# A change to a kernel

A Trainium2 kernel in Tile for eight cores. Each change is traced through the code before it is run; then its result is given, and at the end why.

## The inputs

From the reference program:

~~~python
kernel_name = 'mk_decoder_postln_d1_seqx_r8_1b6bd1'
~~~

The reference program's inputs, by name, type and shape, before any split over the cores:

~~~text
x: bfloat16 [4, 256, 256]
ctx_2048: bfloat16 [4, 1601, 256]
L0_attn_q_wei: bfloat16 [256, 256]
L0_attn_k_wei: bfloat16 [256, 256]
L0_attn_v_wei: bfloat16 [256, 256]
L0_attn_out_wei: bfloat16 [256, 256]
L0_xattn_wq: bfloat16 [256, 256]
L0_xattn_bq: bfloat16 [256]
L0_xattn_wkv: bfloat16 [512, 256]
L0_xattn_bkv: bfloat16 [512]
L0_xattn_wp: bfloat16 [256, 256]
L0_xattn_bp: bfloat16 [256]
L0_ffn_W1: bfloat16 [8, 256, 512]
L0_ffn_b1: bfloat16 [8, 512]
L0_ffn_W2: bfloat16 [8, 512, 512]
L0_ffn_b2: bfloat16 [8, 512]
L0_ffn_W3: bfloat16 [8, 512, 256]
L0_ffn_b3: bfloat16 [8, 256]
L0_ffn_Wg: bfloat16 [256, 8]
L0_ffn_bg: bfloat16 [8]
~~~

## The kernel

This version passes the check below.

~~~python
import concourse.bass as bass
import concourse.tile as tile
from concourse import mybir
F32 = mybir.dt.float32
BF = mybir.dt.bfloat16
I8 = mybir.dt.int8
ACTF = mybir.ActivationFunctionType
OP = mybir.AluOpType
AX = mybir.AxisListType
NKT = 13
NKEY = 1601
NEG = -66504.0
EPS = 1e-5
def input_shard_spec():
    return {
        "x": (("core_a", "core_b"), None, None),
        "ctx_2048": (("core_a", "core_b"), None, None),
    }
def kernel(tc, ins, outs):
    nc = tc.nc
    with tc.sbuf_pool(name="const", bufs=1) as cp, tc.sbuf_pool(name="work", bufs=1) as wk, \
            tc.sbuf_pool(name="rot", bufs=6) as rot, tc.psum_pool(name="ps", bufs=1) as ps:
        _body(tc, nc, ins, outs[0], cp, wk, rot, ps)
def _body(tc, nc, ins, out, cp, wk, rot, pspool):
    ET = mybir.EngineType
    uid = [0]
    def P(name, bank, n=1, dt=F32):
        uid[0] += 1
        return pspool.tile([128, n * (512 if dt == F32 else 1024)], dt, name=f"{name}{uid[0]}", offset=bank * 2048)
    mm = nc.tensor.matmul
    V = nc.vector
    S = nc.scalar
    G = nc.gpsimd
    x = ins["x"]
    ctx = ins["ctx_2048"]
    LNEXP = "natural_log_exp_and_others"
    def W(name, shape, dt=BF):
        return wk.tile(shape, dt, name=name)
    def C(name, shape, dt=BF):
        return cp.tile(shape, dt, name=name)
    def wsrc(name):
        return ins[name].rearrange("(c p) n -> p c n", p=128)
    man = tc.manual_schedule(engines={ET.PE, ET.Activation, ET.DVE, ET.Pool, ET.SP})
    with man:
        x_all = C("x_all", [128, 2, 256])
        kw, qw, vw = (C(n, [128, 2, 256]) for n in ("kw", "qw", "vw"))
        wkv = C("wkv", [128, 4, 256])
        ctx_s = C("ctx_s", [128, NKT, 256])
        ow, wq, wp = (C(n, [128, 2, 256]) for n in ("ow", "wq", "wp"))
        nc.sync.dma_start(out=x_all[:], in_=x[0].rearrange("(t p) d -> p t d", p=128))
        S.dma_start(out=qw[:], in_=wsrc("L0_attn_q_wei"))
        nc.sync.dma_start(out=kw[:], in_=wsrc("L0_attn_k_wei"))
        S.dma_start(out=vw[:], in_=wsrc("L0_attn_v_wei"))
        S.preload_act_table_set(LNEXP)
        nc.sync.dma_start(out=wkv[:], in_=wsrc("L0_xattn_wkv"))
        def ctx_load(a, b):
            nc.sync.dma_start(out=ctx_s[:, a:b, :], in_=ctx[0, a * 128:b * 128, :].rearrange("(k p) d -> p k d", p=128))
        ctx_load(0, 4)
        nc.sync.dma_start(out=wq[:], in_=wsrc("L0_xattn_wq"))
        nc.sync.dma_start(out=ow[:], in_=wsrc("L0_attn_out_wei"))
        ctx_load(4, 8)
        ctx_load(8, 12)
        nc.sync.dma_start(out=ctx_s[0:65, 12, :], in_=ctx[0, 1536:1601, :])
        nc.sync.dma_start(out=wp[:], in_=wsrc("L0_xattn_wp"))
        ident = C("ident", [128, 128])
        junk = C("junk", [128, 128])
        hmc = C("hmc", [128, 4])
        hm4 = C("hm4", [128, 4, 128])
        tri = C("tri", [128, 128])
        selx = C("selx", [128, 2, 128])
        vS = W("vS", [128, 2, 16, 17])
        V2 = W("V2", [128, NKT, 16, 17])
        pT0 = W("pT0", [128, 2, 2, 4, 2, 64])
        pT1 = W("pT1", [128, 2, 2, 4, 2, 64])
        b1p = C("b1p", [128, 4, 128])
        b2r = C("b2r", [32, 128])
        b2T = C("b2T", [128, 4, 2, 4])
        b3p = C("b3p", [128, 256])
        ones = C("ones", [128, 128])
        combp = C("combp", [128, 128])
        ust = C("ust", [128, 128])
        e8 = C("e8", [128, 8, 64])
        eps_t = C("eps_t", [128, 1], F32)
        V.memset(junk[:], 0.0)
        V.memset(ident[:], 1.0)
        V.memset(hmc[:], 1.0)
        V.memset(tri[:], 0.0)
        V.memset(ust[:], 1.0)
        V.memset(eps_t[:], EPS)
        V.memset(vS[:, :, :, 16:17], 1.0)
        V.memset(selx[:], 0.0)
        V.memset(pT1[:, :, :, :, 0, :], 0.0)
        V.memset(V2[:, :, :, 16:17], 1.0)
        V.memset(ones[:], 1.0)
        tpid = nc.tensor.partition_id()
        thalf = nc.tensor.snap(tpid % 2)
        G.affine_select(out=ident[:], in_=ident[:], pattern=[[-1, 128]], compare_op=OP.is_equal, fill=0.0,
                        base=0, channel_multiplier=1)
        for b0 in (0, 64):
            G.affine_select(out=hmc[b0:b0 + 64], in_=hmc[b0:b0 + 64], pattern=[[-16, 4]], compare_op=OP.is_ge, fill=0.0,
                            base=0, channel_multiplier=1)
            G.affine_select(out=hmc[b0:b0 + 64], in_=hmc[b0:b0 + 64], pattern=[[16, 4]], compare_op=OP.is_ge, fill=0.0,
                            base=15, channel_multiplier=-1)
        V.tensor_copy(out=hm4[:], in_=hmc[:].unsqueeze(2).to_broadcast([128, 4, 128]))
        G.affine_select(out=tri[:], in_=tri[:], pattern=[[1, 128]], compare_op=OP.is_ge, fill=NEG,
                        base=0, channel_multiplier=-1)
        ppid = G.partition_id()
        phalf = G.snap(ppid % 2)
        mk = C("mk", [128, 64])
        G.tensor_copy(out=mk[:], in_=tri[:, bass.ds(phalf * 64, 64)])
        for t in range(2):
            G.tensor_copy(out=selx[:, t, t * 64:t * 64 + 64], in_=ident[:, bass.ds(phalf * 64, 64)])
        bq = C("bq", [128, 2])
        bv = C("bv", [128, 256])
        bp = C("bp", [128, 256])
        bg = C("bg", [128, 8])
        wg = C("wg", [128, 2, 8])
        G.dma_start(out=bq[:], in_=ins["L0_xattn_bq"].rearrange("(c p) -> p c", p=128))
        G.dma_start(out=bv[:], in_=ins["L0_xattn_bkv"][None, 256:512].to_broadcast([128, 256]))
        G.dma_start(out=bp[:], in_=ins["L0_xattn_bp"][None, :].to_broadcast([128, 256]))
        G.dma_start(out=bg[:], in_=ins["L0_ffn_bg"][None, :].to_broadcast([128, 8]))
        G.dma_start(out=wg[:], in_=ins["L0_ffn_Wg"].rearrange("(c p) n -> p c n", p=128))
        G.affine_select(out=ust[:], in_=ust[:], pattern=[[1, 128]], compare_op=OP.is_gt, fill=0.0,
                        base=0, channel_multiplier=-1)
        iota1 = C("iota1", [128, 64])
        G.iota(iota1[:], pattern=[[1, 64]], base=1, channel_multiplier=0, allow_small_or_imprecise_dtypes=True)
        G.memset(e8[:], 1.0)
        G.affine_select(out=e8[:], in_=e8[:], pattern=[[-1, 8], [0, 64]], compare_op=OP.is_equal, fill=0.0,
                        base=0, channel_multiplier=1)
        for t in (b1p, b3p, combp):
            G.memset(t[:], 0.0)
        for e2 in range(2):
            G.dma_start(out=b1p[e2 * 4:e2 * 4 + 4], in_=ins["L0_ffn_b1"].rearrange("(q e) (c p) -> e c q p", e=2, p=128)[e2])
        G.dma_start(out=b2r[:], in_=ins["L0_ffn_b2"].rearrange("e (c p) -> (e c) p", p=128))
        G.dma_start(out=b3p[0:8, :], in_=ins["L0_ffn_b3"][:, :])
        W1 = C("W1", [128, 8, 2, 512])
        W2 = C("W2", [128, 8, 4, 512])
        W3 = C("W3", [128, 8, 4, 256])
        for e in range(8):
            nc.sync.dma_start(out=W1[:, e], in_=ins["L0_ffn_W1"][e].rearrange("(c p) h -> p c h", p=128))
            nc.sync.dma_start(out=W2[:, e], in_=ins["L0_ffn_W2"][e].rearrange("(c p) h -> p c h", p=128))
            nc.sync.dma_start(out=W3[:, e], in_=ins["L0_ffn_W3"][e].rearrange("(c p) h -> p c h", p=128))
        def warm(n, bank):
            w = P("warm", bank)
            for _ in range(n):
                mm(w[:], lhsT=junk[:], rhs=junk[:].unsqueeze(1).to_broadcast([128, 4, 128]), start=True, stop=True)
        def tr2(src, bank):
            tp = P("tp", bank, dt=BF)
            for c in range(2):
                nc.tensor.transpose(tp[:, c * 128:(c + 1) * 128], src[:, c * 128:(c + 1) * 128], ident[:])
            return tp
        def ev2(tp, name):
            t = W(name, [128, 2, 128])
            V.tensor_copy(out=t[:], in_=tp[:, 0:256].rearrange("p (c t) -> p c t", c=2))
            return t
        def rstd(mv, name):
            lv = W(name + "_lv", [128, 1], F32)
            rs = W(name + "_rs", [128, 1], F32)
            S.activation(out=lv[:], in_=mv[:, 1:2], func=ACTF.Ln, bias=eps_t[:])
            S.activation(out=rs[:], in_=lv[:], func=ACTF.Exp, scale=-0.5)
            return rs
        def moments(src, name):
            st = W(name + "_st", [128, 6], F32)
            mv = W(name + "_mv", [128, 2], F32)
            V.bn_stats(out=st[:], in_=src)
            V.bn_aggr(out=mv[:], in_=st[:])
            return mv
        def ln_apply(src, dst, mv, rs):
            V.tensor_scalar(out=dst, in0=src, scalar1=mv[:, 0:1], scalar2=rs[:], op0=OP.subtract, op1=OP.mult)
        def qdq(src, dst, i8, name, n):
            am = W(name + "_am", [128, n], F32)
            sc = W(name + "_sc", [128, n], F32)
            iv = W(name + "_iv", [128, n], F32)
            yield V.tensor_reduce(out=am[:], in_=src, axis=AX.X, op=OP.max, apply_absolute_value=True)
            yield V.tensor_scalar(out=sc[:], in0=am[:], scalar1=1.0 / 127.0, scalar2=1e-8, op0=OP.mult, op1=OP.max)
            yield V.reciprocal(out=iv[:], in_=sc[:])
            for i in range(n):
                yield V.tensor_scalar(out=i8[:, i], in0=src[:, i], scalar1=iv[:, i:i + 1], scalar2=None, op0=OP.mult)
            for i in range(n):
                yield V.tensor_scalar(out=dst[:, i], in0=i8[:, i], scalar1=-127.0, scalar2=sc[:, i:i + 1], op0=OP.max, op1=OP.mult)
        def run(gen):
            for _ in gen:
                pass
        wkvT = W("wkvT", [128, 2, 512])
        ctxT = W("ctxT", [128, 2, 1664])
        K2 = W("K2", [128, 2, 1664])
        kts = [list(range(4 * j, min(4 * j + 4, NKT))) for j in range(4)]
        cols = [512, 512, 512, 65]
        def wkv_tr(bank):
            tp = P("wkvt", bank, dt=BF)
            for c in range(2):
                for o in range(4):
                    nc.tensor.transpose(tp[:, c * 512 + o * 128: c * 512 + (o + 1) * 128], wkv[:, o, c * 128:(c + 1) * 128], ident[:])
            return tp
        def ctx_tr(j, bank):
            tp = P("ctxt", bank, dt=BF)
            for i, kt in enumerate(kts[j]):
                w = 65 if kt == 12 else 128
                for c in range(2):
                    nc.tensor.transpose(tp[:, c * 512 + i * 128: c * 512 + i * 128 + w], ctx_s[0:w, kt, c * 128:(c + 1) * 128], ident[0:w, 0:w])
            return tp
        def ctx_ev(j, tp):
            n = cols[j]
            S.copy(out=ctxT[:, :, j * 512: j * 512 + n], in_=tp[:].rearrange("p (c t) -> p c t", c=2)[:, :, 0:n])
        def k_proj(j, bank):
            kp = P("kp", bank, 2)
            n = cols[j]
            for g in range(2):
                for c in range(2):
                    mm(kp[:, g * 512: g * 512 + n], lhsT=wkvT[:, c, g * 128:(g + 1) * 128], rhs=ctxT[:, c, j * 512: j * 512 + n],
                       start=(c == 0), stop=(c == 1))
            return kp
        def k_evac(j, kp):
            n = cols[j]
            S.copy(out=K2[:, :, j * 512: j * 512 + n], in_=kp[:].rearrange("p (g t) -> p g t", g=2)[:, :, 0:n])
        def k_proj1(j, g, bank):
            kp = P("kp", bank)
            n = cols[j]
            for c in range(2):
                mm(kp[:, 0:n], lhsT=wkvT[:, c, g * 128:(g + 1) * 128], rhs=ctxT[:, c, j * 512: j * 512 + n], start=(c == 0), stop=(c == 1))
            V.tensor_copy(out=K2[:, g, j * 512: j * 512 + n], in_=kp[:, 0:n])
        def k_proj3(bank):
            kp = P("kp", bank)
            n = cols[3]
            for g in range(2):
                for c in range(2):
                    mm(kp[:, g * 65:g * 65 + n], lhsT=wkvT[:, c, g * 128:(g + 1) * 128], rhs=ctxT[:, c, 1536:1536 + n], start=(c == 0), stop=(c == 1))
            V.tensor_copy(out=K2[:, :, 1536:1536 + n], in_=kp[:, 0:130].rearrange("p (g t) -> p g t", g=2))
        def v_proj(kt, bank):
            vp = P("vp", bank)
            n = 1 if kt == 12 else 2
            w = 65 if kt == 12 else 128
            for i in range(n):
                for c in range(2):
                    mm(vp[0:w, i * 256:(i + 1) * 256], lhsT=ctxT[:, c, (kt + i) * 128: (kt + i) * 128 + w], rhs=wkvT[:, c, 256:512],
                       start=(c == 0), stop=(c == 1))
            V.tensor_tensor(out=V2[0:w, kt:kt + n, :, 0:16], in0=vp[0:w, 0:256 * n].rearrange("p (t h d) -> p t h d", h=16, d=16),
                            in1=bv[0:w, :].rearrange("p (h d) -> p h d", h=16).unsqueeze(1).to_broadcast([w, n, 16, 16]), op=OP.add)
        warm(3, 0)
        xT = W("xT", [128, 2, 256])
        for c in range(2):
            xt_ps = P("xt", 6 + c, dt=BF)
            for t in range(2):
                nc.tensor.transpose(xt_ps[:, t * 128:(t + 1) * 128], x_all[:, t, c * 128:(c + 1) * 128], ident[:])
            V.tensor_copy(out=xT[:, c], in_=xt_ps[:, 0:256])
        warm(1, 0)
        q_ps = [P("q", 6), P("q", 7)]
        xTo = xT[:].rearrange("p c (b u) -> p c b u", b=2)[:, :, :, bass.ds(thalf * 64, 64)]
        qbd = W("qbd", [128, 2, 2, 4, 64])
        for g in range(2):
            for c in range(2):
                mm(q_ps[g][:, 0:128], lhsT=qw[:, c, g * 128:(g + 1) * 128], rhs=xTo[:, c], start=(c == 0), stop=(c == 1))
            V.tensor_tensor(out=qbd[:, g], in0=q_ps[g][:, 0:128].rearrange("p (b i) -> p b i", b=2).unsqueeze(2).to_broadcast([128, 2, 4, 64]),
                            in1=hm4[:, :, 0:64].unsqueeze(1).to_broadcast([128, 2, 4, 64]), op=OP.mult)
        kT = W("kT", [128, 2, 256])
        k_ps = [P("k", 4), P("k", 5)]
        for g in range(2):
            for c in range(2):
                mm(k_ps[g][:, 0:256], lhsT=kw[:, c, g * 128:(g + 1) * 128], rhs=xT[:, c, :], start=(c == 0), stop=(c == 1))
            S.copy(out=kT[:, g], in_=k_ps[g][:, 0:256])
        s_t = [P("s0", 0, 2), P("s1", 2, 2), P("s2", 4, 2)]
        def self_scores(s, kt, blk, first):
            for g in range(2):
                for h in range(2):
                    mm(s[:, h * 512 + g * 256: h * 512 + (g + 1) * 256], lhsT=kT[h * 64:(h + 1) * 64, g, kt * 128:(kt + 1) * 128],
                       rhs=qbd[h * 64:(h + 1) * 64, g, blk], start=(first and g == 0), stop=(g == 1), skip_group_check=True)
        def self_exp(s, pT, blk):
            S.activation(out=pT[:, :, :, :, blk, :].rearrange("p h g j i -> p (h g j) i"), in_=s[:].rearrange("p (a i) -> p a i", i=64),
                         func=ACTF.Exp, scale=0.25)
        def mask(s):
            for h in range(2):
                mm(s[:, h * 512:(h + 1) * 512], lhsT=ident[:], rhs=mk[:].unsqueeze(1).to_broadcast([128, 8, 64]), start=True, stop=False, skip_group_check=True)
        mask(s_t[1])
        self_scores(s_t[0], 0, 1, True)
        self_exp(s_t[0], pT0, 1)
        self_scores(s_t[1], 0, 0, False)
        self_exp(s_t[1], pT0, 0)
        mask(s_t[2])
        self_scores(s_t[2], 1, 1, False)
        self_exp(s_t[2], pT1, 1)
        v_ps = P("v", 6)
        for t in range(2):
            for c in range(2):
                mm(v_ps[:, t * 256:(t + 1) * 256], lhsT=xT[:, c, t * 128:(t + 1) * 128], rhs=vw[:, c, :], start=(c == 0), stop=(c == 1))
        wqd = W("wqd", [128, 2, 256])
        i8w = W("i8w", [128, 2, 256], I8)
        run(qdq(wq[:], wqd[:], i8w[:], "wq", 2))
        V.tensor_copy(out=vS[:, :, :, 0:16], in_=v_ps[:].rearrange("p (t h d) -> p t h d", t=2, h=16))
        tpk = wkv_tr(7)
        S.copy(out=wkvT[:], in_=tpk[:].rearrange("p (c o) -> p c o", c=2))
        tp0 = ctx_tr(0, 0)
        ctx_ev(0, tp0)
        o_ps = P("o", 6)
        o3 = o_ps[:, 0:272].rearrange("p (h d) -> p h d", d=17)
        for t, pT in enumerate((pT0, pT1)):
            for h in range(16):
                mm(o3[:, h, :], lhsT=pT[:, h // 4 % 2, h // 8, h % 4], rhs=vS[:, t, h, :], start=(t == 0 and h == 0), stop=(t == 1),
                   skip_group_check=True)
        tp1 = ctx_tr(1, 1)
        ctx_ev(1, tp1)
        rden = W("rden", [128, 2, 16], F32)
        o_s = W("o_s", [128, 256])
        V.reciprocal(out=rden[:, 0], in_=o3[:, :, 16])
        V.tensor_tensor(out=o_s[:].rearrange("p (h d) -> p h d", h=16), in0=o3[:, :, 0:16],
                        in1=rden[:, 0].unsqueeze(2).to_broadcast([128, 16, 16]), op=OP.mult)
        tp = tr2(o_s, 3)
        oT = ev2(tp, "oT")
        a_ps = P("a", 7)
        for t in range(2):
            mm(a_ps[:, 0:256], lhsT=selx[:, t, :], rhs=x_all[:, t, :], start=(t == 0), stop=False)
        tpw = P("wqt", 6, dt=BF)
        for c in range(2):
            for o in range(2):
                nc.tensor.transpose(tpw[:, c * 256 + o * 128: c * 256 + (o + 1) * 128], wqd[:, o, c * 128:(c + 1) * 128], ident[:])
        for c in range(2):
            mm(a_ps[:, 0:256], lhsT=oT[:, c, :], rhs=ow[:, c, :], start=False, stop=(c == 1))
        kp0 = k_proj(0, 4)
        kp1 = k_proj(1, 0)
        tp2 = ctx_tr(2, 2)
        tp3 = ctx_tr(3, 6)
        warm(2, 3)
        mv1 = moments(a_ps[:, 0:256], "l1")
        rs1 = rstd(mv1, "l1")
        wqT = W("wqT", [128, 2, 256])
        S.copy(out=wqT[:], in_=tpw[:, 0:512].rearrange("p (c o) -> p c o", c=2))
        k_evac(0, kp0)
        k_evac(1, kp1)
        mx, mn, nd, D, Dv, kq, r8, r127, sx = (W("q1" + n, [128, 1], F32) for n in ("mx", "mn", "nd", "D", "Dv", "kq", "r8", "r127", "sx"))
        V.tensor_reduce(out=mx[:], in_=a_ps[:, 0:256], axis=AX.X, op=OP.max)
        V.tensor_reduce(out=mn[:], in_=a_ps[:, 0:256], axis=AX.X, op=OP.min)
        V.tensor_scalar(out=nd[:], in0=mx[:], scalar1=-1.0, scalar2=mv1[:, 0:1], op0=OP.mult, op1=OP.add)
        V.tensor_scalar(out=r8[:], in0=rs1[:], scalar1=1e8, scalar2=None, op0=OP.mult)
        V.scalar_tensor_tensor(out=D[:], in0=mn[:], scalar=mv1[:, 0:1], in1=nd[:], op0=OP.subtract, op1=OP.min)
        V.tensor_scalar(out=r127[:], in0=rs1[:], scalar1=-1.0 / 127.0, scalar2=None, op0=OP.mult)
        V.reciprocal(out=Dv[:], in_=D[:])
        V.tensor_scalar(out=sx[:], in0=D[:], scalar1=r127[:], scalar2=1e-8, op0=OP.mult, op1=OP.max)
        V.tensor_scalar(out=kq[:], in0=Dv[:], scalar1=-127.0, scalar2=r8[:], op0=OP.mult, op1=OP.min)
        i8 = W("i8", [128, 256], I8)
        x1q = W("x1q", [128, 256])
        V.tensor_scalar(out=i8[:], in0=a_ps[:, 0:256], scalar1=mv1[:, 0:1], scalar2=kq[:], op0=OP.subtract, op1=OP.mult)
        V.tensor_scalar(out=x1q[:], in0=i8[:], scalar1=-127.0, scalar2=sx[:], op0=OP.max, op1=OP.mult)
        tp = tr2(x1q, 3)
        x1T = ev2(tp, "x1T")
        warm(1, 0)
        ctx_ev(2, tp2)
        ctx_ev(3, tp3)
        q2_ps = [P("q2", 4), P("q2", 5)]
        q2T = W("q2T", [128, 2, 128])
        q2bd = W("q2bd", [128, 2, 4, 128])
        for g in range(2):
            for c in range(2):
                mm(q2_ps[g][:, 0:128], lhsT=wqT[:, c, g * 128:(g + 1) * 128], rhs=x1T[:, c, :], start=(c == 0), stop=(c == 1))
        warm(2, 0)
        for g in range(2):
            V.scalar_tensor_tensor(out=q2bd[:, g], in0=q2_ps[g][:, 0:128].unsqueeze(1).to_broadcast([128, 4, 128]),
                                   scalar=bq[:, g:g + 1], in1=hm4[:], op0=OP.add, op1=OP.mult)
        x1 = W("x1", [128, 256], F32)
        ln_apply(a_ps[:, 0:256], x1[:], mv1, rs1)
        steps = [(kt, g) for kt in range(NKT) for g in range(2)]
        pend = {}
        o2_ps = P("o2", 6)
        o23 = o2_ps[:, 0:272].rearrange("p (h d) -> p h d", d=17)
        def score(i):
            kt, g = steps[i]
            w = 65 if kt == 12 else 128
            s = P("sx", (i % 3) * 2, 2)
            for h in range(2):
                mm(s[0:w, h * 512:(h + 1) * 512], lhsT=K2[h * 64:(h + 1) * 64, g, kt * 128: kt * 128 + w], rhs=q2bd[h * 64:(h + 1) * 64, g],
                   start=True, stop=True)
            p = rot.tile([128, 8, 128], BF, name="p_x")
            S.activation(out=p[0:w], in_=s[0:w].rearrange("p (h i) -> p h i", h=8), func=ACTF.Exp, scale=0.25)
            pend[i] = p
        def av(i):
            kt, g = steps[i]
            w = 65 if kt == 12 else 128
            p = pend.pop(i)
            for h in range(8):
                mm(o23[:, g * 8 + h, :], lhsT=p[0:w, h, :], rhs=V2[0:w, kt, g * 8 + h, :], start=(i == 0 and h == 0), stop=(kt == NKT - 1),
                   skip_group_check=True)
        x1b = W("x1b", [128, 256], F32)
        x1h = W("x1h", [128, 256])
        x1l = W("x1l", [128, 256])
        G.tensor_tensor(out=x1b[:], in0=x1[:], in1=bp[:], op=OP.add)
        G.tensor_copy(out=x1h[:], in_=x1b[:])
        G.tensor_tensor(out=x1l[:], in0=x1b[:], in1=x1h[:], op=OP.subtract)
        wpd = W("wpd", [128, 2, 256])
        wpT = W("wpT", [128, 2, 256])
        cs = W("cs", [128, 8], F32)
        n = len(steps)
        for p in range(NKT):
            score(2 * p)
            score(2 * p + 1)
            if p in (2, 4, 6, 8, 9, 10, 11, 12):
                warm(2 if p >= 10 else 1, 7)
            if p in (0, 1, 3, 5, 7, 8, 9):
                v_proj((0, 1, 3, 5, 7, 8, 9).index(p) * 2, 7)
            if p in (2, 4):
                k_proj1(2, (p - 2) // 2, 7)
            if p == 6:
                k_proj3(7)
            if p == 11:
                tpw = P("wpt", 7, dt=BF)
                for c in range(2):
                    for o in range(2):
                        nc.tensor.transpose(tpw[:, c * 256 + o * 128: c * 256 + (o + 1) * 128], wpd[:, o, c * 128:(c + 1) * 128], ident[:])
                V.tensor_copy(out=wpT[:], in_=tpw[:, 0:512].rearrange("p (c o) -> p c o", c=2))
            if p == 9:
                run(qdq(wp[:], wpd[:], i8w[:], "wp", 2))
            if p == 10:
                tpb = P("b2t", 7, dt=BF)
                nc.tensor.transpose(tpb[:, 0:32], b2r[:], ident[0:32, 0:32])
                V.tensor_copy(out=b2T[:].rearrange("p q e c -> p (q e c)"), in_=tpb[:, 0:32])
            if p == 12:
                cs_ps = P("cs", 7)
                for c in range(2):
                    mm(cs_ps[:, 0:8], lhsT=ones[:], rhs=wg[:, c, :], start=(c == 0), stop=(c == 1))
                V.tensor_copy(out=cs[:], in_=cs_ps[:, 0:8])
            if p >= 1:
                if p >= 2:
                    av(2 * p - 3)
                av(2 * p - 2)
        av(n - 3)
        a2_ps = P("a2", 4)
        a2t_ps = P("a2t", 5)
        for j, t in enumerate((x1h, x1l)):
            mm(a2_ps[:, 0:256], lhsT=ident[:], rhs=t[:], start=(j == 0), stop=False)
        for j, t in enumerate((x1h, x1l)):
            for g in range(2):
                mm(a2t_ps[:, g * 128:(g + 1) * 128], lhsT=t[:, g * 128:(g + 1) * 128], rhs=ident[:], start=(j == 0 and g == 0), stop=False,
                   skip_group_check=True)
        av(n - 2)
        av(n - 1)
        h1_ps = [None] * 4
        h2_ps = [None] * 4
        def bias1(q, bank):
            h1_ps[q] = P("h1p", bank)
            mm(h1_ps[q][:], lhsT=b1p[:, q, :], rhs=e8[:], start=True, stop=False, skip_group_check=True)
        def bias2(q, banks):
            h2_ps[q] = [P("h2p", bk) for bk in banks]
            k = 2 // len(banks)
            for i, t in enumerate(h2_ps[q]):
                V.tensor_copy(out=t[:, 0:k * 256].rearrange("p (a s) -> p a s", s=64),
                              in_=b2T[:, q, i * k:(i + 1) * k].rearrange("p e c -> p (e c)").unsqueeze(2).to_broadcast([128, k * 4, 64]))
        V.reciprocal(out=rden[:, 1], in_=o23[:, :, 16])
        o2 = W("o2s", [128, 256], F32)
        V.tensor_tensor(out=o2[:].rearrange("p (h d) -> p h d", h=16), in0=o23[:, :, 0:16],
                        in1=rden[:, 1].unsqueeze(2).to_broadcast([128, 16, 16]), op=OP.mult)
        o2q = W("o2q", [128, 256])
        run(qdq(o2[:].unsqueeze(1), o2q[:].unsqueeze(1), i8[:].unsqueeze(1), "o2", 1))
        for q in range(4):
            bias1(q, q)
        warm(1, 6)
        warm(3, 7)
        tp = tr2(o2q, 7)
        o2T = ev2(tp, "o2T")
        bias2(0, [6])
        for g in range(2):
            for c in range(2):
                mm(a2t_ps[:, g * 128:(g + 1) * 128], lhsT=wpT[:, c, g * 128:(g + 1) * 128], rhs=o2T[:, c, :], start=False, stop=(c == 1),
                   skip_group_check=True)
        for c in range(2):
            mm(a2_ps[:, 0:256], lhsT=o2T[:, c, :], rhs=wpT[:, c, :], start=False, stop=(c == 1))
        a2T = W("a2T", [128, 2, 128])
        S.copy(out=a2T[:], in_=a2t_ps[:, 0:256].rearrange("p (g t) -> p g t", g=2))
        mv2 = moments(a2_ps[:, 0:256], "l2")
        rs2 = rstd(mv2, "l2")
        g_ps = P("g", 7)
        for c in range(2):
            mm(g_ps[:, 0:8], lhsT=a2T[:, c, :], rhs=wg[:, c, :], start=(c == 0), stop=(c == 1))
        warm(3, 5)
        nmean, nmr, nm, gd = (W(n, [128, 1], F32) for n in ("nmean", "nmr", "nm", "gd"))
        u, lg, m8, ge, slot = (W(n, [128, 8], F32) for n in ("u", "lg", "m8", "ge", "slot"))
        msk = W("msk", [128, 8])
        x2b = W("x2b", [128, 256])
        V.tensor_scalar(out=nmean[:], in0=mv2[:, 0:1], scalar1=-1.0, scalar2=None, op0=OP.mult)
        V.scalar_tensor_tensor(out=u[:], in0=cs[:], scalar=nmean[:], in1=g_ps[:, 0:8], op0=OP.mult, op1=OP.add)
        V.scalar_tensor_tensor(out=lg[:], in0=u[:], scalar=rs2[:], in1=bg[:], op0=OP.mult, op1=OP.add)
        V.tensor_tensor(out=nmr[:], in0=nmean[:], in1=rs2[:], op=OP.mult)
        S.activation(out=x2b[:], in_=a2_ps[:, 0:256], func=ACTF.Identity, scale=rs2[:], bias=nmr[:])
        V.max(out=m8[:], in_=lg[:])
        V.tensor_scalar(out=msk[:], in0=lg[:], scalar1=m8[:, 1:2], scalar2=None, op0=OP.is_ge)
        V.tensor_scalar(out=nm[:], in0=m8[:, 0:1], scalar1=-1.0, scalar2=None, op0=OP.mult)
        S.activation(out=ge[:], in_=lg[:], func=ACTF.Exp, bias=nm[:], accum_out=gd[:])
        S.preload_act_table(ACTF.Gelu)
        pos_ps = P("pos", 7)
        mm(pos_ps[:, 0:8], lhsT=ust[:], rhs=msk[:], start=True, stop=True)
        warm(2, 5)
        V.scalar_tensor_tensor(out=slot[:], in0=pos_ps[:, 0:8], scalar=1.0, in1=msk[:], op0=OP.add, op1=OP.mult)
        sel = W("sel", [128, 8, 64])
        xgT = W("xgT", [128, 4, 2, 2, 64])
        def mksel(q):
            es = slice(q * 2, q * 2 + 2)
            V.tensor_tensor(out=sel[:, es], in0=iota1[:].unsqueeze(1).to_broadcast([128, 2, 64]),
                            in1=slot[:, es].unsqueeze(2).to_broadcast([128, 2, 64]), op=OP.is_equal)
        xg_ps = [None] * 4
        def gather(q, bank):
            xg_ps[q] = P("xg", bank)
            for c in range(2):
                mm(xg_ps[q][:, c * 128:(c + 1) * 128], lhsT=x2b[:, c * 128:(c + 1) * 128], rhs=sel[:, 2 * q:2 * q + 2, :],
                   start=(c == 0), stop=(c == 1), skip_group_check=True)
        def gevac(q, eng):
            f = S.copy if eng is S else V.tensor_copy
            f(out=xgT[:, q].rearrange("p c e s -> p (c e s)"), in_=xg_ps[q][:, 0:256])
        h1 = W("h1", [128, 4, 2, 4, 64])
        h2 = W("h2", [128, 4, 2, 4, 64])
        eo = W("eo", [128, 4, 256])
        selT = W("selT", [128, 4, 128])
        combT = W("combT", [128, 128])
        rgd = W("rgd", [128, 1], F32)
        comb = W("comb", [128, 8], F32)
        selw = W("selw", [128, 8, 64])
        def l1(q):
            ps = h1_ps[q]
            for e2 in range(2):
                for m in range(4):
                    o = e2 * 256 + m * 64
                    for c in range(2):
                        mm(ps[:, o:o + 64], lhsT=W1[:, 2 * q + e2, c, m * 128:(m + 1) * 128], rhs=xgT[:, q, c, e2, :], start=False, stop=(c == 1), skip_group_check=True)
            S.activation(out=h1[:, q], in_=ps[:].rearrange("p (e c s) -> p e c s", e=2, c=4), func=ACTF.Gelu)
        def l2(q):
            nb = len(h2_ps[q])
            for e2 in range(2):
                ps = h2_ps[q][e2 if nb == 2 else 0]
                for m in range(4):
                    o = m * 64 + (e2 * 256 if nb == 1 else 0)
                    for c in range(4):
                        mm(ps[:, o:o + 64], lhsT=W2[:, 2 * q + e2, c, m * 128:(m + 1) * 128], rhs=h1[:, q, e2, c, :], start=False, stop=(c == 3), skip_group_check=True)
                if nb == 2:
                    S.activation(out=h2[:, q, e2], in_=ps[:, 0:256].rearrange("p (c s) -> p c s", c=4), func=ACTF.Gelu)
            if nb == 1:
                S.activation(out=h2[:, q], in_=h2_ps[q][0][:].rearrange("p (e c s) -> p e c s", e=2, c=4), func=ACTF.Gelu)
        def l3(q, bank):
            ps = P("eop", bank)
            for c in range(4):
                for e2 in range(2):
                    mm(ps[e2 * 64:(e2 + 1) * 64, 0:256], lhsT=h2[:, q, e2, c, :], rhs=W3[:, 2 * q + e2, c, :], start=(c == 0), stop=(c == 3), skip_group_check=True)
            V.tensor_copy(out=eo[:, q, :], in_=ps[:, 0:256])
        mksel(0)
        gather(0, 5)
        mksel(1)
        gather(1, 7)
        gevac(0, V)
        mksel(2)
        l1(0)
        gather(2, 5)
        gevac(1, V)
        mksel(3)
        l1(1)
        gather(3, 7)
        gevac(2, V)
        gevac(3, V)
        l1(2)
        l1(3)
        bias2(1, [0])
        bias2(2, [1])
        V.reciprocal(out=rgd[:], in_=gd[:])
        V.scalar_tensor_tensor(out=comb[:], in0=ge[:], scalar=rgd[:], in1=msk[:], op0=OP.mult, op1=OP.mult)
        V.tensor_tensor(out=selw[:], in0=sel[:], in1=comb[:].unsqueeze(2).to_broadcast([128, 8, 64]), op=OP.mult)
        V.tensor_copy(out=combp[:, 0:8], in_=comb[:])
        y_ps = P("y", 5)
        ln_apply(a2_ps[:, 0:256], y_ps[:, 0:256], mv2, rs2)
        bias2(3, [2, 3])
        l2(0)
        l2(1)
        tp = P("selt", 7, dt=BF)
        for q in range(4):
            nc.tensor.transpose(tp[:, q * 128:(q + 1) * 128], selw[:, 2 * q:2 * q + 2, :], ident[:])
        nc.tensor.transpose(tp[:, 512:640], combp[:], ident[:])
        V.tensor_copy(out=selT[:], in_=tp[:, 0:512].rearrange("p (q t) -> p q t", q=4))
        V.tensor_copy(out=combT[:], in_=tp[:, 512:640])
        l2(2)
        l3(0, 4)
        l3(1, 6)
        l3(2, 0)
        l2(3)
        S.preload_act_table_set(LNEXP)
        mm(y_ps[:, 0:256], lhsT=combT[:], rhs=b3p[:], start=False, stop=False, skip_group_check=True)
        for q in range(3):
            mm(y_ps[:, 0:256], lhsT=selT[:, q, :], rhs=eo[:, q, :], start=False, stop=False, skip_group_check=True)
        l3(3, 7)
        mm(y_ps[:, 0:256], lhsT=selT[:, 3, :], rhs=eo[:, 3, :], start=False, stop=True, skip_group_check=True)
        mv3 = moments(y_ps[:, 0:256], "l3")
        rs3 = rstd(mv3, "l3")
        y = W("y", [128, 256])
        ln_apply(y_ps[:, 0:256], y[:], mv3, rs3)
    every = W("every", [128, 8, 256])
    with tc.collective(replica_groups=[list(range(8))], shared_outs=[every[:]], sems=1) as cc:
        (recv,) = cc.sems
        inc = cc.remote_dma_broadcast_einops(every[:], y[:], remote_sem=recv, repeat="R p f -> S p R f")
        cc.wait_inc(recv, inc, acquire=[every[:]])
    ev = every[:].rearrange("p (b h) d -> p b h d", h=2)
    for h in range(2):
        for blk, eng in enumerate((nc.sync, nc.scalar)):
            r = blk * 128 + h * 64
            eng.dma_start(out=out[:, r:r + 64, :].rearrange("b p d -> p b d"), in_=ev[blk * 64:(blk + 1) * 64, :, h, :])
~~~

## The check

Each version is built for the chip and then run in the instruction-level simulator with its race detector on. The run must end, and the outputs must be finite and agree with the reference within bounds. A version can fail by a data race, a semaphore race, a deadlock, NaN or inf, wrong values, a read of memory that it has not written, or a refusal by the build. The simulator fills memory that was never written with NaN and refuses most reads of bytes that still belong to an earlier tile. Tile gives a tile its slot at its first write; tiles of one tag take their slots in the order in which the code first writes them, while other ready work may be reordered; a deadlock over slots is found when the kernel is built.

## Change 1, to the kernel above

~~~diff
--- before.py
+++ after.py
@@ -4,12 +4,13 @@
 F32 = mybir.dt.float32
 BF = mybir.dt.bfloat16
 I8 = mybir.dt.int8
+I32 = mybir.dt.int32
 ACTF = mybir.ActivationFunctionType
 OP = mybir.AluOpType
 AX = mybir.AxisListType
 NKT = 13
 NKEY = 1601
-NEG = -66504.0
+NEG_A, NEG_B = 408.0, -163.0
 EPS = 1e-5
 def input_shard_spec():
     return {
@@ -102,10 +103,11 @@
             G.affine_select(out=hmc[b0:b0 + 64], in_=hmc[b0:b0 + 64], pattern=[[16, 4]], compare_op=OP.is_ge, fill=0.0,
                             base=15, channel_multiplier=-1)
         V.tensor_copy(out=hm4[:], in_=hmc[:].unsqueeze(2).to_broadcast([128, 4, 128]))
-        G.affine_select(out=tri[:], in_=tri[:], pattern=[[1, 128]], compare_op=OP.is_ge, fill=NEG,
+        G.affine_select(out=tri[:], in_=tri[:], pattern=[[1, 128]], compare_op=OP.is_ge, fill=NEG_B,
                         base=0, channel_multiplier=-1)
         ppid = G.partition_id()
         phalf = G.snap(ppid % 2)
+        id408 = C("id408", [128, 128])
         mk = C("mk", [128, 64])
         G.tensor_copy(out=mk[:], in_=tri[:, bass.ds(phalf * 64, 64)])
         for t in range(2):
@@ -237,6 +239,7 @@
             V.tensor_tensor(out=V2[0:w, kt:kt + n, :, 0:16], in0=vp[0:w, 0:256 * n].rearrange("p (t h d) -> p t h d", h=16, d=16),
                             in1=bv[0:w, :].rearrange("p (h d) -> p h d", h=16).unsqueeze(1).to_broadcast([w, n, 16, 16]), op=OP.add)
         warm(3, 0)
+        V.tensor_scalar(out=id408[:], in0=ident[:], scalar1=NEG_A, scalar2=None, op0=OP.mult)
         xT = W("xT", [128, 2, 256])
         for c in range(2):
             xt_ps = P("xt", 6 + c, dt=BF)
@@ -269,7 +272,7 @@
                          func=ACTF.Exp, scale=0.25)
         def mask(s):
             for h in range(2):
-                mm(s[:, h * 512:(h + 1) * 512], lhsT=ident[:], rhs=mk[:].unsqueeze(1).to_broadcast([128, 8, 64]), start=True, stop=False, skip_group_check=True)
+                mm(s[:, h * 512:(h + 1) * 512], lhsT=id408[:], rhs=mk[:].unsqueeze(1).to_broadcast([128, 8, 64]), start=True, stop=False, skip_group_check=True)
         mask(s_t[1])
         self_scores(s_t[0], 0, 1, True)
         self_exp(s_t[0], pT0, 1)
@@ -560,6 +563,13 @@
         y_ps = P("y", 5)
         ln_apply(a2_ps[:, 0:256], y_ps[:, 0:256], mv2, rs2)
         bias2(3, [2, 3])
+        okf = W("okf", [128, 40])
+        bad_f = W("bad_f", [1, 1], F32)
+        bad_i = W("bad_i", [1, 1], I32)
+        rd = rden[:].rearrange("p a h -> p (a h)")
+        V.tensor_scalar(out=okf[:, 0:32], in0=rd, scalar1=1e-30, scalar2=None, op0=OP.is_ge)
+        V.scalar_tensor_tensor(out=okf[:, 0:32], in0=rd, scalar=1e25, in1=okf[:, 0:32], op0=OP.is_le, op1=OP.mult)
+        V.tensor_scalar(out=okf[:, 32:40], in0=slot[:], scalar1=64.0, scalar2=None, op0=OP.is_le)
         l2(0)
         l2(1)
         tp = P("selt", 7, dt=BF)
@@ -568,6 +578,10 @@
         nc.tensor.transpose(tp[:, 512:640], combp[:], ident[:])
         V.tensor_copy(out=selT[:], in_=tp[:, 0:512].rearrange("p (q t) -> p q t", q=4))
         V.tensor_copy(out=combT[:], in_=tp[:, 512:640])
+        ok_ps = P("ok", 4)
+        mm(ok_ps[0:1, 0:40], lhsT=ones[:, 0:1], rhs=okf[:], start=True, stop=True)
+        V.tensor_reduce(out=bad_f[:], in_=ok_ps[0:1, 0:40], axis=AX.X, op=OP.add)
+        V.tensor_scalar(out=bad_i[:], in0=bad_f[:], scalar1=-1.0, scalar2=5120.0, op0=OP.mult, op1=OP.add)
         l2(2)
         l3(0, 4)
         l3(1, 6)
@@ -583,6 +597,123 @@
         rs3 = rstd(mv3, "l3")
         y = W("y", [128, 256])
         ln_apply(y_ps[:, 0:256], y[:], mv3, rs3)
+    bad = nc.values_load(bad_i[0:1, 0:1], min_val=0, max_val=5120)
+    with tc.If(bad > 0, preferred_fallthrough_block=False):
+        def softmax_pv(s, nk, oh, vsl):
+            nt = (nk + 127) // 128
+            V.tensor_reduce(out=mx_[:], in_=s, axis=AX.X, op=OP.max)
+            V.tensor_scalar(out=mx_[:], in0=mx_[:], scalar1=-0.25, scalar2=None, op0=OP.mult)
+            S.activation(out=f_p[:, 0:nk], in_=s, func=ACTF.Exp, scale=0.25, bias=mx_[:], accum_out=den[:])
+            tp = P("f_t", 4, 2, dt=BF)
+            for t in range(nt):
+                w = min(128, nk - t * 128)
+                nc.tensor.transpose(tp[0:w, t * 128:(t + 1) * 128], f_p[:, t * 128:t * 128 + w], ident[:])
+                V.tensor_copy(out=f_pT[0:w, t, :], in_=tp[0:w, t * 128:(t + 1) * 128])
+            o = P("f_o", 6)
+            for t in range(nt):
+                w = min(128, nk - t * 128)
+                mm(o[:, 0:16], lhsT=f_pT[0:w, t, :], rhs=vsl(t, w), start=(t == 0), stop=(t == nt - 1))
+            V.reciprocal(out=den[:], in_=den[:])
+            V.tensor_scalar(out=oh, in0=o[:, 0:16], scalar1=den[:], scalar2=None, op0=OP.mult)
+        mx_ = W("f_mx", [128, 1], F32)
+        den = W("f_den", [128, 1], F32)
+        f_p = W("f_p", [128, NKEY])
+        f_pT = W("f_pT", [128, NKT, 128])
+        negt = W("negt", [128, 128])
+        V.memset(negt[:], NEG_B)
+        for h in range(16):
+            g, hf, j = h // 8, h // 4 % 2, h % 4
+            r = slice(hf * 64, hf * 64 + 64)
+            s = P("f_s", 0)
+            for b in range(2):
+                q = slice(b * 64, b * 64 + 64)
+                mm(s[q, 0:256], lhsT=qbd[r, g, b, j, :], rhs=kT[r, g, :], start=True, stop=False, skip_group_check=True)
+                mm(s[q, b * 128:b * 128 + 128], lhsT=mk[:], rhs=id408[:], start=False, stop=True, skip_group_check=True)
+            mm(s[0:64, 128:256], lhsT=id408[:, 0:64], rhs=negt[:], start=False, stop=True, skip_group_check=True)
+            softmax_pv(s[:, 0:256], 256, o_s[:, h * 16:(h + 1) * 16], lambda t, w: vS[0:w, t, h, 0:16])
+        a_ps = P("f_a", 7)
+        for t in range(2):
+            mm(a_ps[:, 0:256], lhsT=selx[:, t, :], rhs=x_all[:, t, :], start=(t == 0), stop=False)
+        tp = tr2(o_s, 0)
+        V.tensor_copy(out=oT[:], in_=tp[:, 0:256].rearrange("p (c t) -> p c t", c=2))
+        for c in range(2):
+            mm(a_ps[:, 0:256], lhsT=oT[:, c, :], rhs=ow[:, c, :], start=False, stop=(c == 1))
+        mv = moments(a_ps[:, 0:256], "f1")
+        rs = rstd(mv, "f1")
+        ln_apply(a_ps[:, 0:256], x1[:], mv, rs)
+        run(qdq(x1[:].unsqueeze(1), x1q[:].unsqueeze(1), i8[:].unsqueeze(1), "fx", 1))
+        tp = tr2(x1q, 0)
+        V.tensor_copy(out=x1T[:], in_=tp[:, 0:256].rearrange("p (c t) -> p c t", c=2))
+        for g in range(2):
+            q2 = P("f_q2", 1 + g)
+            for c in range(2):
+                mm(q2[:, 0:128], lhsT=wqT[:, c, g * 128:(g + 1) * 128], rhs=x1T[:, c, :], start=(c == 0), stop=(c == 1))
+            V.scalar_tensor_tensor(out=q2bd[:, g], in0=q2[:, 0:128].unsqueeze(1).to_broadcast([128, 4, 128]),
+                                   scalar=bq[:, g:g + 1], in1=hm4[:], op0=OP.add, op1=OP.mult)
+        V.tensor_tensor(out=x1b[:], in0=x1[:], in1=bp[:], op=OP.add)
+        for h in range(16):
+            g, hf, j = h // 8, h // 4 % 2, h % 4
+            r = slice(hf * 64, hf * 64 + 64)
+            s = P("f_s", 0, 4)
+            for k in range(4):
+                w = cols[k]
+                mm(s[:, k * 512:k * 512 + w], lhsT=q2bd[r, g, j, :], rhs=K2[r, g, k * 512:k * 512 + w], start=True, stop=True)
+            softmax_pv(s[:, 0:NKEY], NKEY, o2[:, h * 16:(h + 1) * 16], lambda t, w: V2[0:w, t, h, 0:16])
+        run(qdq(o2[:].unsqueeze(1), o2q[:].unsqueeze(1), i8[:].unsqueeze(1), "fo", 1))
+        tp = tr2(o2q, 0)
+        V.tensor_copy(out=o2T[:], in_=tp[:, 0:256].rearrange("p (c t) -> p c t", c=2))
+        a2 = P("f_a2", 1)
+        for c in range(2):
+            mm(a2[:, 0:256], lhsT=o2T[:, c, :], rhs=wpT[:, c, :], start=(c == 0), stop=(c == 1))
+        V.tensor_tensor(out=x1[:], in0=a2[:, 0:256], in1=x1b[:], op=OP.add)
+        mv = moments(x1[:], "f2")
+        rs = rstd(mv, "f2")
+        ln_apply(x1[:], x1b[:], mv, rs)
+        V.tensor_copy(out=x2b[:], in_=x1b[:])
+        tp = tr2(x2b, 0)
+        V.tensor_copy(out=o2T[:], in_=tp[:, 0:256].rearrange("p (c t) -> p c t", c=2))
+        gp = P("f_g", 1)
+        for c in range(2):
+            mm(gp[:, 0:8], lhsT=o2T[:, c, :], rhs=wg[:, c, :], start=(c == 0), stop=(c == 1))
+        V.tensor_tensor(out=lg[:], in0=gp[:, 0:8], in1=bg[:], op=OP.add)
+        V.max(out=m8[:], in_=lg[:])
+        V.tensor_scalar(out=msk[:], in0=lg[:], scalar1=m8[:, 1:2], scalar2=None, op0=OP.is_ge)
+        V.tensor_scalar(out=nm[:], in0=m8[:, 0:1], scalar1=-1.0, scalar2=None, op0=OP.mult)
+        S.activation(out=ge[:], in_=lg[:], func=ACTF.Exp, bias=nm[:], accum_out=gd[:])
+        pp = P("f_pos", 2)
+        mm(pp[:, 0:8], lhsT=ust[:], rhs=msk[:], start=True, stop=True)
+        V.scalar_tensor_tensor(out=slot[:], in0=pp[:, 0:8], scalar=1.0, in1=msk[:], op0=OP.add, op1=OP.mult)
+        V.reciprocal(out=rgd[:], in_=gd[:])
+        V.scalar_tensor_tensor(out=comb[:], in0=ge[:], scalar=rgd[:], in1=msk[:], op0=OP.mult, op1=OP.mult)
+        V.tensor_copy(out=combp[:, 0:8], in_=comb[:])
+        tp = P("f_t", 0, dt=BF)
+        nc.tensor.transpose(tp[:, 0:128], combp[:], ident[:])
+        V.tensor_copy(out=combT[:], in_=tp[:, 0:128])
+        yp = P("f_y", 7)
+        mm(yp[:, 0:256], lhsT=combT[:], rhs=b3p[:], start=True, stop=False, skip_group_check=True)
+        for win in range(2):
+            V.tensor_tensor(out=sel[:], in0=iota1[:].unsqueeze(1).to_broadcast([128, 8, 64]),
+                            in1=slot[:].unsqueeze(2).to_broadcast([128, 8, 64]), op=OP.is_equal)
+            V.tensor_tensor(out=selw[:], in0=sel[:], in1=comb[:].unsqueeze(2).to_broadcast([128, 8, 64]), op=OP.mult)
+            V.tensor_scalar(out=slot[:], in0=slot[:], scalar1=64.0, scalar2=None, op0=OP.subtract)
+            tp = P("f_t", 0, dt=BF)
+            for q in range(4):
+                nc.tensor.transpose(tp[:, q * 128:(q + 1) * 128], selw[:, 2 * q:2 * q + 2, :], ident[:])
+            V.tensor_copy(out=selT[:], in_=tp[:, 0:512].rearrange("p (q t) -> p q t", q=4))
+            for q in range(4):
+                gather(q, 1)
+                gevac(q, V)
+                bias1(q, 2)
+                l1(q)
+                warm(1, 3)
+                bias2(q, [3])
+                l2(q)
+                l3(q, 4)
+                mm(yp[:, 0:256], lhsT=selT[:, q, :], rhs=eo[:, q, :], start=False, stop=(win == 1 and q == 3), skip_group_check=True)
+        V.tensor_tensor(out=x1b[:], in0=yp[:, 0:256], in1=x1b[:], op=OP.add)
+        mv = moments(x1b[:], "f3")
+        rs = rstd(mv, "f3")
+        ln_apply(x1b[:], y[:], mv, rs)
     every = W("every", [128, 8, 256])
     with tc.collective(replica_groups=[list(range(8))], shared_outs=[every[:]], sems=1) as cc:
         (recv,) = cc.sems
~~~

### Trace

1. The diff in order.
 - Constants: `I32` is added; `NEG` becomes `NEG_A, NEG_B = 408.0, -163.0`.
 - `tri` is filled with `NEG_B`; a new const tile `id408` [128,128] bf16 is written by VectorE after `warm(3, 0)`.
 - `mask` uses `lhsT=id408[:]` on banks 2-5.
 - After `bias2(3, [2, 3])`: `okf` [128,40], `bad_f`, `bad_i` and three VectorE operations on `rden` and `slot`.
 - After the `combT` copy: `ok_ps` in bank 4, one matmul, a reduce, and an affine into int32.
 - After the manual schedule: `values_load` and `tc.If(bad > 0)` holding a complete slow path that rewrites `y`, with new tiles `f_mx`, `f_den`, `f_p`, `f_pT`, `negt` and PSUM tiles in banks 0-7.

2. Mask values. 408 = 51·8 and 163 needs eight bits, so both are exact in bf16; the product is -66504 in fp32. Each masked score is 408·(-163) plus the score, and Exp at scale 0.25 gives 0. Unmasked entries are 408·0 = 0. `id408` is symmetric, so `id408.T @ mk` is 408·mk. No remaining line uses `NEG`. Values are kept.

3. Who writes `id408` before `mask` reads it? `V.tensor_scalar(out=id408[:], in0=ident[:], ...)` follows Pool's `affine_select` on `ident` by dependency, and `mask(s_t[1])` is later in code. VectorE now waits on `ident` there, but the next VectorE work, the `xT` copies, follows PE transposes that read `ident` as well. Pool's `affine_select` on `ident` does not wait on that VectorE instruction: its input from VectorE (`ident`) is an earlier memset. No cycle.

4. The `okf` reads. `rden[:, 0]` is written after self attention and `rden[:, 1]` after cross attention, all 128 partitions; `slot` is complete before `mksel`. Columns 0:32 and 32:40 cover all 40 columns. The in-place `scalar_tensor_tensor` reads and writes the same elements with one tensor input from `rden`, both in SBUF starting at partition 0. No unwritten read.

5. Bank 4 at `ok_ps`. The previous tenant is `a2_ps`, whose last readers are `x2b` on ScalarE and `ln_apply(a2_ps[:, 0:256], y_ps...)` on VectorE; both come before in code. The next is `l3(0, 4)`, after the reduce. PE order is l2(0), l2(1), transposes, ok matmul, l2(2), l3(0). VectorE order is bias2(3), the three okf operations, selT, combT, reduce, bad_i, eo copies. The ok matmul waits for okf, which VectorE issues before anything that waits on those transposes. The reduce waits for the ok matmul; l3(0) waits for the reduce. No cycle.

6. Does the new `start=True` spoil seeded accumulation? By the PSUM page of the Trainium skill, such a matmul clears bits in the whole bank over the quadrants written: here bank 4, partitions 0-31. `l3(0, 4)` opens both partition halves with `start=(c == 0)`, so it does not depend on old bits. `y_ps` is in bank 5 and the seeded h2 tiles are in 6, 0, 1, 2 and 3. Untouched.

7. Count. The largest sum is 40·128 = 5120, and `bad_i` = 5120 − sum. All terms are exact integers in fp32, so it is 0 when every check holds, within `min_val=0, max_val=5120`. `bad_f` is fp32, so the add reduction is not low precision. A matmul with `lhsT=ones[:, 0:1]` gives one output row at partition 0; VectorE reads PSUM and writes SBUF, which is legal.

8. Is the branch taken? It needs a denominator above 1e30 or below 1e-25, or more than 64 rows for one expert. The version before has only 64 slots per expert and passes, so overflow is unlikely on the drawn data; ordinary denominators sum some hundred to 1601 exponentials. The body is probably skipped, but it must still build.

9. The slow path's operands, self part. For h=0, `qbd[0:64, 0, b, 0, :]` is [64,64] and `kT[0:64, 0, :]` [64,256], giving `s[q, 0:256]` at partitions 0 or 64. For h=6, g=0, hf=1, j=2, rows 64:128. For h=15, g=1, hf=1, j=3. `mk.T @ id408` gives the causal term at columns b·128, and `negt` masks block 1 for the first 64 queries. Row tile plus full-K accumulation in one bank matches in shape what `mask` plus `self_scores` issue; PE completes matmuls in order, and here the different K extents write in one chain.

10. The slow path, cross part. `f_s` with n=4 spans banks 0-3 (512+512+512+65 columns = 1601). `f_t` is 2048 bf16 in banks 4-5; t=12 ends at column 1664. `f_o` is bank 6. `f_p` has 1601 columns and the last transpose is 65 wide into `tp[0:65]`. The V slices are `vS[0:w, t, h, 0:16]` and `V2[0:65, 12, h, 0:16]`; all written. Each matmul stays in one bank.

11. The expert windows. Slots run to 128 at most; window 0 matches 1..64, then `slot` drops by 64. Banks used: `f_t` 0, xg 1, h1p 2, warm and h2p 3, eop 4, yp 7. `warm(1, 3)` sets the bits of all 512 columns of bank 3 so that the VectorE seed is added onto, as `l2` with `start=False` needs. Values hold in code order.

12. Question: can slots deadlock here, since the body is outside `man`? `bias1(q, 2)` and the `bias2(q, [3])` copy read only constants; if a scheduler that reorders could first-write them early, they would hold bank 2 or 3 while the cross `f_s` needs banks 0-3; their release waits on `l1`/`l2`, which wait on the cross result. That would be a cycle found at build. Whether tiles with explicit `offset=` in overlapping banks are taken in code order is not shown; priority follows code order, yet ready work can pass. This stays open as the principal risk.

13. Names and space. New `W` names (`f1_st`, `fx_am`, `fo_am`, `f2_*`, `f3_*`) do not repeat earlier ones. Rebound Python names such as `a_ps` and `tp` are not read later under their old meaning. The added SBUF is `f_p` 3202 B, `f_pT` 3328 B, and about 1 KiB of small tiles; large weights are 64 KiB in total and the rest is far below the usable 208 KiB, so no close total.

14. After the branch. `y` is written in `man` and perhaps again inside the `If`, and the broadcast reads it afterwards. A core that takes the branch only arrives later; the collective's own semaphore is outside the branch on every core. No ScalarE activation follows, so table state does not matter.

15. Weighing. The executed path keeps its values, and its banks and waits close; the riskiest new executed access is `ok_ps` in bank 4, closed by the reduce that precedes `l3(0, 4)`. What remains is a build-time slot cycle or refusal in the unexecuted body, possible but not established by the printed lines. The forecast is a pass.

Verdict before the run: it passes the check (chance of passing: 70 in 100).

### Result

The version passed the check.

## Why change 1 passed

A near version deadlocked:

~~~text
concourse.bass_interp.DeadlockException: Deadlock detected!
Tile h2p100_1113 (needed by I-1115, InstTensorCopy from kernel.py::445) is waiting for a slot of tag 'offset=10240 bytes=2048 bufs=1 align_bytes=32' of pool 'ps' (bufs=1); all of that tag's slots are held by y98_1110.
If the tiles on a line above must be live at the same time, raise bufs= for their tag or give some of them another tag.
If tiles on the same bytes must be live at the same time, give one of them other bytes, for example with offset= or a larger ring window.
[cut]
~~~

From that version to this one:

~~~diff
--- before.py
+++ after.py
@@ -563,5 +563,5 @@
         y_ps = P("y", 5)
         ln_apply(a2_ps[:, 0:256], y_ps[:, 0:256], mv2, rs2)
-        bias2(3, [2, 5])
+        bias2(3, [2, 3])
         okf = W("okf", [128, 40])
         bad_f = W("bad_f", [1, 1], F32)
@@ -579,5 +579,5 @@
         V.tensor_copy(out=selT[:], in_=tp[:, 0:512].rearrange("p (q t) -> p q t", q=4))
         V.tensor_copy(out=combT[:], in_=tp[:, 512:640])
-        ok_ps = P("ok", 3)
+        ok_ps = P("ok", 4)
         mm(ok_ps[0:1, 0:40], lhsT=ones[:, 0:1], rhs=okf[:], start=True, stop=True)
         V.tensor_reduce(out=bad_f[:], in_=ok_ps[0:1, 0:40], axis=AX.X, op=OP.add)
~~~

The easiest place to break is the new PSUM tile `ok_ps` and the seeded `h2p` tiles around it. In the printed version `ok_ps = P("ok", 4)` takes the bank of `a2_ps`, whose last readers, the `x2b` activation and `ln_apply(a2_ps[:, 0:256], y_ps[:, 0:256], mv2, rs2)`, come earlier. Its own reader, `V.tensor_reduce(out=bad_f[:], in_=ok_ps[0:1, 0:40], ...)`, precedes `l3(0, 4)`, so the slot is freed in code order. `bias2(3, [2, 3])` takes two banks whose earlier tiles, `h1_ps[2]` and `h1_ps[3]`, were last read in `l1(2)` and `l1(3)`.

The near version wrote `bias2(3, [2, 5])`. Bank 5 starts at 5·2048 = 10240, the offset in the message, and its holder `y98_1110` is the `y_ps = P("y", 5)` tile. That tile was just seeded and lives until `ln_apply(y_ps[:, 0:256], y[:], mv3, rs3)`. The last expert output feeding it needs `l2(3)`, which needs the h2 tile that waits for the bank. The rule, from the message, is that two live tiles cannot share one slot. Bank 3 breaks this cycle; `ok_ps` then had to leave bank 3, because the second `h2p` tile of q=3 holds it until `l2(3)`, after the `ok` reduce.

On a chip. No chip run of this version is shown, and a pass in the simulator leaves that open.

The trace in hindsight. Steps 4 to 6 decided it for the executed code, but step 5 followed bank 4 only; that `bias2(3, [2, 3])` stays clear of `y_ps` in bank 5 was mentioned in step 6 merely as to accumulation bits.

Step 13: "large weights are 64 KiB in total" holds for the expert weights. Per partition in bf16, `W1` is 8·2·512·2 = 16384 bytes, `W2` 32768 and `W3` 16384, which is indeed 65536 bytes, so that figure stands for these three; "about 1 KiB of small tiles" omits little that matters.

Step 8's skipped branch is a guess about the data; not run separately. Its "some hundred to 1601 exponentials" is wrong for self attention: under the causal mask a query's denominator sums between 1 and 256 unmasked exponentials, and only cross attention sums 1601. Step 12's doubt about a build-time slot cycle in the `If` body is settled: it built.

To carry over. When a PSUM tile pinned with `offset=` is added or moved, list the live tile in that bank and check that its last reader does not depend on the new tile.
